# A change to a kernel

A Trainium2 kernel in raw Bass. Each change is traced through the code before it is run; then its result is given, and at the end why.

## The inputs

The reference program's inputs, by name, type and shape:

~~~text
x: float32 [16, 64, 512]
ctx_4096: float32 [16, 64, 512]
mask_1x1xSxS2_bk0: bool [1, 1, 64, 64]
L0_ffn_weight: float32 [512, 512]
L0_ffn_bias: float32 [512]
L0_ffn_centroids: float32 [64, 512]
L0_ffn_assignments: int32 [512]
L1_xattn_Wq: float32 [512, 4096]
L1_xattn_Wk: float32 [512, 1024]
L1_xattn_Wv: float32 [512, 1024]
L1_xattn_Wo: float32 [4096, 512]
L1_xattn_q_norm_w: float32 [128]
L1_xattn_k_norm_w: float32 [128]
L1_ffn_W: float32 [512, 512]
L1_ffn_b: float32 [512]
L1_ffn_A: float32 [64, 512]
L1_ffn_B: float32 [512, 64]
L1_ffn_gate_w: float32 [4, 512]
L1_ffn_gate_b: float32 [4]
L2_xattn_Wq: float32 [512, 4096]
L2_xattn_Wk: float32 [512, 1024]
L2_xattn_Wv: float32 [512, 1024]
L2_xattn_Wo: float32 [4096, 512]
L2_ffn_W_gate: float32 [1376, 512]
L2_ffn_W_up: float32 [1376, 512]
L2_ffn_W_down: float32 [512, 1376]
L3_ffn_gate_w: int32 [512, 1792]
L3_ffn_gate_z: int32 [4, 1792]
L3_ffn_gate_s: float32 [4, 1792]
L3_ffn_up_w: int32 [512, 1792]
L3_ffn_up_z: int32 [4, 1792]
L3_ffn_up_s: float32 [4, 1792]
L3_ffn_down_w: int32 [1792, 512]
L3_ffn_down_z: int32 [14, 512]
L3_ffn_down_s: float32 [14, 512]
~~~

## The kernel

This version passes the check below. Parts that the changes do not touch are left out, as marked.

~~~python
from contextlib import ExitStack
import numpy as np
import concourse.bass as bass
from concourse import mybir
F32 = mybir.dt.float32
F32R = mybir.dt.float32r
I32 = mybir.dt.int32
ALU = mybir.AluOpType
ACT = mybir.ActivationFunctionType
AX = mybir.AxisListType
P = 128
B, C, N = 16, 64, 512
D = N
KT = D // P
T = B * C
NT = T // P
# ... lines 17 to 24 left out
        self.eng, self.sem, self.count, self.turn = eng, sem, 0, 0
# ... lines 26 to 34 left out
        self.before, self.per, self.start = self.count, per, start
# ... lines 36 to 39 left out
        self.count = self.before + turns * self.per
# ... lines 41 to 67 left out
def context_attention(m):
    ph, nc = Phase(), m.nc
    SCALE = 1.0 / 8.0
    BODY = 4
    TURNS = NT // BODY
    STEPS = BODY * 2 * KT
# ... lines 74 to 83 left out
    mx, nbias, total, rtotal = (m.sb(f"l0_{n}", [P, STEPS]) for n in ("max", "nbias", "total", "rtotal"))
# ... lines 85 to 88 left out
    s_score, s_nbias, s_exp, s_rt = m.layer_sem("l0_scores"), m.layer_sem("l0_nbias"), m.layer_sem("l0_exp"), m.layer_sem("l0_rtotal")
    s_prob, s_probT, s_hi, s_lo = m.layer_sem("l0_probs"), m.layer_sem("l0_probT"), m.layer_sem("l0_probT_high"), m.layer_sem("l0_probT_low")
    s_out, s_add = m.layer_sem("l0_out"), m.layer_sem("l0_added")
    s_ord, s_ln, s_kv = m.layer_sem("l0_dve_order"), m.layer_sem("l0_stats_ready"), m.s_kv_ctx
# ... lines 93 to 131 left out
    def gpsimd(pool):
        pool.sem_inc(s_low, BODY)
        with pool.Fori(0, TURNS) as i:
# ... lines 135 to 149 left out
            for j in range(STEPS):
                pool.wait_ge(s_rt, i * STEPS + j + 1)
                pool.tensor_tensor(prob[:, j % 4, :], prob[:, j % 4, :], rtotal[:, j:j + 1].to_broadcast([P, D]), ALU.mult).then_inc(s_prob, 1)
                u, at = j // 8, j % 8
# ... lines 154 to 240 left out
class TileFeed:
    def __init__(self, m, name, layer):
# ... lines 243 to 246 left out
        self.s_xn, self.s_T = m.layer_sem(f"{name}_xn"), m.layer_sem(f"{name}_xn_turned")
        self.s_hi, self.s_lo = m.layer_sem(f"{name}_xT_high"), m.layer_sem(f"{name}_xT_low")
        self.s_used = m.layer_sem(f"{name}_xT_used")
    def normalise(self, ve, i, u):
        t = i * 2 + u
        ve.tensor_scalar(self.xn[:, u, :], self.m.x[:, bass.ds(t, 1), :].rearrange("p o n -> p (o n)"),
                         self.m.mean[:, bass.ds(t, 1)], self.m.rstd[:, bass.ds(t, 1)],
                         ALU.subtract, ALU.mult).then_inc(self.s_xn, 1)
    def low(self, ve, i, u):
        ve.wait_ge(self.s_hi, i * 2 + u + 1)
        ve.tensor_tensor(self.xT[1][:, u, :, :], self.ps[u][:, :].rearrange("p (k n) -> p k n", k=KT),
                         self.xT[0][:, u, :, :].bitcast(F32), ALU.subtract).then_inc(self.s_lo, 1)
    def high(self, act, i, u):
        act.wait_ge(self.s_T, i * 2 + u + 1)
        act.wait_ge(self.s_used, i * 2 + u + 1)
        act.activation(self.xT[0][:, u, :, :], self.ps[u][:, :].rearrange("p (k n) -> p k n", k=KT),
                       ACT.Copy).then_inc(self.s_hi, 1)
# ... lines 264 to 268 left out
def clustered_linear(m):
    ph = Phase()
    NC, THRESHOLD, SHARPNESS = 64, 0.01, 10.0
    feed = TileFeed(m, "c0", 0)
    raw = m.raw[:, 0:KT * D].rearrange("p (k n) -> p k n", k=KT)
    rawc = m.raw[:, KT * D:KT * (D + NC)].rearrange("p (k n) -> p k n", k=KT)
    w = [m.sb(f"c0_w_{h}", [P, KT, D], F32R) for h in ("high", "low")]
    cen = [m.sb(f"c0_centroids_{h}", [P, KT, NC], F32R) for h in ("high", "low")]
# ... lines 277 to 285 left out
    minef = m.sb("c0_partition_f", [NC, 1])
    onehot = m.sb("c0_onehot", [NC, D])
    chit = m.sb("c0_cluster_hit", [NC, 1])
    chitb = m.sb("c0_cluster_hit_wide", [NC, P])
    colsel = m.sb("c0_column_hit", [P, D])
# ... lines 291 to 299 stand in the diff
        sp.wait_ge(m.s_ln[1], 1)
        sp.dma_start(brow[:, :], m.d["c0_bias"]).then_inc(s_small, 16)
        sp.dma_start(owner[:, :], m.d["c0_owner"].to_broadcast([NC, D])).then_inc(s_small, 16)
    ph.sync = sync
# ... lines 304 to 322 stand in the diff
            for u in range(2):
                act.wait_ge(s_dense, i * 2 + u + 1)
                act.activation(dense[:, bass.ds(i * 2 + u, 1), :].rearrange("p o n -> p (o n)"), dense_ps[u][:, :], ACT.Copy).then_inc(s_densec, 1)
        act.wait_ge(s_shift, 1)
        act.activation(prob[:, :, :], prob[:, :, :], ACT.Exp, scale=SHARPNESS).then_inc(s_exp, 1)
        act.wait_ge(s_col, 1)
        act.activation(colsel[:, :], col_ps[:, :], ACT.Copy).then_inc(s_colc, 1)
    ph.scalar = scalar
    def vector(ve):
# ... lines 332 to 345 left out
        ve.tensor_tensor(prob[:, :, :], dots[:, :, :], wide(mx), ALU.subtract).then_inc(s_shift, 1)
        ve.wait_ge(s_exp, 1)
        order.link(ve.tensor_reduce(tot[:, :], prob[:, :, :], AX.X, ALU.add))
        order.link(ve.reciprocal(mx[:, :], tot[:, :]))
        order.link(ve.tensor_tensor(prob[:, :, :], prob[:, :, :], wide(mx), ALU.mult))
        ve.tensor_scalar(prob[:, :, :], prob[:, :, :], THRESHOLD, None, ALU.is_gt).then_inc(s_hits, 1)
# ... lines 352 to 358 stand in the diff
        order.link(ve.tensor_scalar(chit[:, :], count_ps[0:NC, 0:1], 0.5, None, ALU.is_gt))
        ve.tensor_copy(chitb[:, :], chit[:, 0:1].to_broadcast([NC, P])).then_inc(s_chit, 1)
        ve.wait_ge(s_colc, 1)
        ve.wait_ge(s_densec, NT)
        with ve.Fori(0, NT) as i:
# ... lines 364 to 367 left out
            ve.tensor_tensor(xt, xt, y, ALU.add).then_inc(s_add, 1)
            ve.wait_ge(s_add, i + 1)
            tile_stats(ve, order, m, i)
            order.end(NT)
        finish_stats(ve, order, m, m.s_ln[2])
# ... lines 373 to 391 stand in the diff
                pe.sem_inc(feed.s_used, 1)
        pe.wait_ge(s_hits, 1)
        for t in range(NT):
            last = pe.matmul(count_ps[0:NC, 0:1], prob[:, t, :], m.ones_col[:, :], start=(t == 0), stop=(t == NT - 1))
        last.then_inc(s_count, 1)
# ... lines 397 to 400 left out
def attention(m, rotary, n, layer):
    ph = Phase()
    G, HD, HG, KV = 8, 128, 4, 256
    STEPS = NT
    HALF = STEPS // 2
    HB = B // 2
# ... lines 407 to 413 left out
    else:
        qsq = m.sb(f"{n}_q_squared", [P, 2, HB, 2, P])
        xn = qsq[:, 0, 0:4, :, :].rearrange("p b h r -> p (b h r)").rearrange("p (u n) -> p u n", u=2)
    wq = [m.sb(f"{n}_wq_{h}", [P, KT, HG * HD], F32R) for h in ("high", "low")]
    wkv = [m.sb(f"{n}_wkv_{h}", [P, KT, KV], F32R) for h in ("high", "low")]
    wo = [m.sb(f"{n}_wo_{h}", [P, HG, D], F32R) for h in ("high", "low")]
    kn = m.sb(f"{n}_k", [P, 2, HD])
    kT = [m.sb(f"{n}_kT_{h}", [P, 2, P], F32R) for h in ("high", "low")]
# ... lines 422 to 424 left out
    o = [m.sb(f"{n}_heads_{h}", [P, HG, 2, C], F32R) for h in ("high", "low")]
    vark, rk, halfk, tmpk = (m.sb(f"{n}_k_{h}", [P, 2]) for h in ("var", "rms", "half", "tmp"))
    if not rotary:
        varq, rq, halfq, tmpq = (m.sb(f"{n}_q_{h}", [P, HALF, 4]) for h in ("var", "rms", "half", "tmp"))
        bitsq = m.sb(f"{n}_q_bits", [P, HALF, 4], I32)
    mx, nb, tot, rt = (m.sb(f"{n}_{h}", [P, 4]) for h in ("max", "nbias", "total", "rtotal"))
    q_ps, kv_ps, kT_ps, s_ps, pT_ps, o_ps, y_ps = m.ps[0:2], m.ps[2], m.ps[3], m.ps[4], m.ps[5], m.ps[6], m.ps[7]
    raw_wq = m.raw[:, 0:2048].rearrange("p (k n) -> p k n", k=KT)
    raw_wkv = m.raw[:, 2048:3072].rearrange("p (k n) -> p k n", k=KT)
    raw_wo = m.raw[:, 3072:5120].rearrange("p (k n) -> p k n", k=HG)
    S = lambda h: m.layer_sem(f"{n}_{h}")
    l_wq, l_wkv, l_wo = S("wq_loaded"), S("wkv_loaded"), S("wo_loaded")
    t_wq = S("wq_split")
    t_wkv, t_wkvl = S("wkv_high"), S("wkv_low")
    t_wo, t_wol = S("wo_high"), S("wo_low")
    s_xn, s_xT, s_xh, s_xl = S("xn"), S("xn_turned"), S("xT_high"), S("xT_low")
    s_q, s_qh, s_qsq, s_ql = S("q"), S("q_high"), S("q_squared"), S("q_low")
    s_kv, s_kss, s_kn, s_vh, s_vl = S("kv"), S("k_sums"), S("k_normed"), S("v_high"), S("v_low")
    s_kt, s_kth, s_ktl, s_rq = S("kT"), S("kT_high"), S("kT_low"), S("q_rms")
    s_s, s_nb, s_e, s_rt, s_pn = S("scores"), S("nbias"), S("exp"), S("rtotal"), S("probs")
    s_pt, s_pth, s_ptl = S("probT"), S("probT_high"), S("probT_low")
    s_pv, s_pv0, s_oh, s_ol, s_wo, s_add = S("heads"), S("heads_first_batch"), S("heads_high"), S("heads_low"), S("projected"), S("added")
    s_ord, s_vq, s_qs = S("dve_order"), S("q_var"), S("q_sums")
    s_th, s_mk, s_qc, s_qr = S("tanh"), S("masked"), S("q_cos_sin"), S("q_turned")
    if rotary:
# ... lines 450 to 453 left out
        maskT_in, maskT = m.sb(f"{n}_maskT_in", [C, C], mybir.dt.uint8), m.sb(f"{n}_maskT", [C, C])
        anyq, none = m.sb(f"{n}_any", [P, C]), m.sb(f"{n}_none", [P, 1])
        onesw = m.sb(f"{n}_ones", [C, P])
        s_tab, s_mT, s_any = S("tables_loaded"), S("maskT_ready"), S("any_key")
    else:
# ... lines 459 to 464 stand in the diff
        return g * 8 + c + 1
    def next_step(g, s, more):
        return (g, s + 1) if s + 1 < STEPS else (g + 1, 0) if more else None
    def before(g, s, back, first):
        return (g, s - back) if s >= back else None if first else (g - 1, s - back + STEPS)
    def next_chunk(g, s, more):
        return (g, 4 + s) if s < 4 else (g + 1, s - 4) if more else None
    def divide(eng, g, s):
        eng.wait_ge(s_rt, step(g, s))
        eng.tensor_tensor(prob[:, :, :], prob[:, :, :], rt[:, :].unsqueeze(2).broadcast_to([P, 4, KW]), ALU.mult).then_inc(s_pn, 1)
    def sync(sp):
        w_d = m.d[f"{n}_w"]
        if rotary:
            sp.wait_ge(m.s_ln[layer], 1)
            for dst, src in ((cosT, "cosT"), (sinT, "sinT"), (cosk, "cosk"), (sink, "sink")):
                sp.dma_start(dst[:, :], m.d[src]).then_inc(s_tab, 16)
# ... lines 481 to 483 left out
        else:
            sp.wait_ge(m.s_ln[layer], 1)
            sp.dma_start(nw[:, :], m.d[f"{n}_norm_w"]).then_inc(s_tab, 16)
        def loads(g):
            for dst, a, b, done in ((raw_wq, 0, 2048, l_wq), (raw_wkv, 2048, 3072, l_wkv), (raw_wo, 3072, 5120, l_wo)):
                src = (w_d[g] if isinstance(g, int) else w_d[bass.ds(g, 1)].rearrange("o p n -> (o p) n"))[:, a:b]
                yield m.raw[:, a:b], src, done
        for dst, src, done in loads(0):
            sp.dma_start(dst, src).then_inc(done, 16)
        with sp.Fori(0, G - 1) as g:
            for (dst, src, done), (split, per) in zip(loads(g + 1), ((t_wq, 2 * HG), (t_wkvl, 1), (t_wol, HG))):
                sp.wait_ge(split, (g + 1) * per)
                sp.dma_start(dst, src).then_inc(done, 16)
    ph.sync = sync
    def gpsimd(pool):
        def split_wq(g, h):
# ... lines 500 to 503 left out
            pool.tensor_tensor(wq[0][:, :, c], raw_wq[:, :, c], m.zero[:, 0:1].unsqueeze(2).broadcast_to([P, KT, HD]), ALU.add).then_inc(t_wq, 1)
            pool.wait_ge(t_wq, g * 2 * HG + 2 * h + 1)
            pool.tensor_tensor(wq[1][:, :, c], raw_wq[:, :, c], wq[0][:, :, c].bitcast(F32), ALU.subtract).then_inc(t_wq, 1)
        def low_wkv(g):
            pool.wait_ge(t_wkv, g + 1)
            pool.tensor_tensor(wkv[1][:, :, :], raw_wkv, wkv[0][:, :, :].bitcast(F32), ALU.subtract).then_inc(t_wkvl, 1)
        def low_wo(g, h):
            pool.wait_ge(t_wo, g * HG + h + 1)
            pool.tensor_tensor(wo[1][:, h, :], raw_wo[:, h, :], wo[0][:, h, :].bitcast(F32), ALU.subtract).then_inc(t_wol, 1)
# ... lines 513 to 527 left out
        def turn_q(g, c):
            half, h, k = c // 4, c % 4, c % 2
            qv = qa[:, k, :].rearrange("p (b r) -> p b r", b=HB)
            pool.wait_ge(s_qc, chunk(g, c))
            pool.tensor_tensor(qa[:, k, :], qa[:, k, :], qb[:, k, :], ALU.add).then_inc(s_qr, 1)
            pool.wait_ge(s_qh, chunk(g, c))
            dst = [a[:, half, :, h // 2, (h % 2) * C:(h % 2 + 1) * C] for a in q]
            pool.tensor_tensor(dst[1], qv, dst[0].bitcast(F32), ALU.subtract).then_inc(s_ql, 1)
        pool.wait_ge(m.s_ln[layer], 1)
# ... lines 537 to 549 left out
    def scalar(act):
        with act.Fori(0, NT // 2) as i:
            for u in range(2):
                act.wait_ge(s_xT, i * 2 + u + 1)
                act.activation(m.kvT[0][:, :, bass.ds((i * 2 + u) * P, P), 1], q_ps[u][:, :].rearrange("p (k t) -> p k t", k=KT),
                               ACT.Copy).then_inc(s_xh, 1)
        def high_q(g, c):
            half, h = c // 4, c % 4
# ... lines 558 to 561 left out
            else:
                act.wait_ge(s_q, chunk(g, c) + 8)
                src = q_ps[c % 2][:, :].rearrange("p (b r) -> p b r", b=HB)
                act.activation(dst, src, ACT.Copy).then_inc(s_qh, 1)
                act.activation(qsq[:, half, :, h // 2, (h % 2) * C:(h % 2 + 1) * C], src, ACT.Square).then_inc(s_qsq, 1)
        def kv_parts(g, s):
            act.wait_ge(s_kv, step(g, s) + STEPS)
            if not rotary:
# ... lines 570 to 572 left out
                src = kv_ps[:, :].rearrange("p (b w) -> p b w", b=2)[:, :, HD:KV]
# ... lines 574 to 598 left out
        def group(g, first=False, more=True):
            for s in range(STEPS):
                ahead, queries_of = next_step(g, s, more), next_chunk(g, s, more)
# ... lines 602 to 624 left out
                act.wait_ge(s_pt, step(g, s))
                act.activation(pT[0][:, 0:cols], pT_ps[:, 0:cols], ACT.Copy).then_inc(s_pth, 1)
# ... lines 627 to 642 left out
    def vector(ve):
        order = Order(ve, s_ord)
        with ve.Fori(0, NT // 2) as i:
            order.loop(i, 0)
            for u in range(2):
                t = i * 2 + u
                ve.tensor_scalar(xn[:, u, :], m.x[:, bass.ds(t, 1), :].rearrange("p o n -> p (o n)"),
                                 m.mean[:, bass.ds(t, 1)], m.rstd[:, bass.ds(t, 1)], ALU.subtract, ALU.mult).then_inc(s_xn, 1)
            for u in range(2):
                ve.wait_ge(s_xh, i * 2 + u + 1)
                ve.tensor_tensor(m.kvT[1][:, :, bass.ds((i * 2 + u) * P, P), 1], q_ps[u][:, :].rearrange("p (k t) -> p k t", k=KT),
                                 m.kvT[0][:, :, bass.ds((i * 2 + u) * P, P), 1].bitcast(F32), ALU.subtract).then_inc(s_xl, 1)
# ... lines 655 to 671 left out
        def low_q(g, c):
            half, h = c // 4, c % 4
            src = q_ps[c % 2][:, :].rearrange("p (b r) -> p b r", b=HB)
            if rotary:
                low, high = slice(0, C), slice(C, P)
                a, b = (t[:, c % 2, :].rearrange("p (b r) -> p b r", b=HB) for t in (qa, qb))
                ve.wait_ge(s_q, chunk(g, c) + 8)
                ve.wait_ge(s_ql, chunk(g, c) - 2 + 2)
                ve.tensor_tensor(a, src, cosT[:, :].unsqueeze(1).broadcast_to([P, HB, C]), ALU.mult)
                ve.tensor_tensor(b[low], src[high], sinT[high, :].unsqueeze(1).broadcast_to([C, HB, C]), ALU.mult)
                ve.tensor_tensor(b[high], src[low], sinT[low, :].unsqueeze(1).broadcast_to([C, HB, C]), ALU.mult).then_inc(s_qc, 1)
            else:
                dst = [a[:, half, :, h // 2, (h % 2) * C:(h % 2 + 1) * C] for a in q]
                ve.wait_ge(s_qsq, chunk(g, c))
                ve.tensor_tensor(dst[1], src, dst[0].bitcast(F32), ALU.subtract).then_inc(s_ql, 1)
        def norm_k(g, s):
            if rotary:
                ve.wait_ge(s_vh, step(g, s))
                ve.tensor_tensor(ka[:, :], kv_ps[:, 0:HD], cosk[:, :], ALU.mult)
                half = HD // 2
                ve.tensor_tensor(kb[:, 0:half], kv_ps[:, half:HD], sink[:, 0:half], ALU.mult)
                order.link(ve.tensor_tensor(kb[:, half:HD], kv_ps[:, 0:half], sink[:, half:HD], ALU.mult))
                ve.tensor_tensor(kn[:, 0, :], ka[:, :], kb[:, :], ALU.add).then_inc(s_kn, 1)
                ve.tensor_tensor(v[1][:, s % 2, 0, :], kv_ps[:, HD:KV], v[0][:, s % 2, 0, :].bitcast(F32), ALU.subtract).then_inc(s_vl, 1)
            else:
                ve.wait_ge(s_kss, step(g, s))
                order.link(ve.tensor_scalar(vark[:, :], vark[:, :], 1.0 / HD, EPS, ALU.mult, ALU.add))
                rsqrt(ve, order, rk[:, :], vark[:, :], m.bits[:, 0:2], halfk[:, :], tmpk[:, :])
                src = kv_ps[:, :].rearrange("p (b w) -> p b w", b=2)
                ve.wait_ge(s_vh, step(g, s))
                ve.tensor_tensor(kn[:, :, :], src[:, :, 0:HD], rk[:, :].unsqueeze(2).broadcast_to([P, 2, HD]), ALU.mult).then_inc(s_kn, 1)
                ve.tensor_tensor(v[1][:, s % 2, :, :], src[:, :, HD:KV], v[0][:, s % 2, :, :].bitcast(F32), ALU.subtract).then_inc(s_vl, 1)
        def low_kT(g, s):
            ve.wait_ge(s_kth, step(g, s))
            if rotary:
                ve.tensor_tensor(kT[1][:, 0, :], kT_ps[:, 0:P], kT[0][:, 0, :].bitcast(F32), ALU.subtract).then_inc(s_ktl, 1)
            else:
                ve.scalar_tensor_tensor(kT[1][:, :, :], kT_ps[:, 0:2 * P].rearrange("p (b t) -> p b t", b=2), wqk[:, 0:1],
# ... lines 710 to 716 stand in the diff
        def heads_low(g, s):
            ve.wait_ge(s_oh, step(g, s))
            ve.tensor_tensor(o[1][:, :, :, :].rearrange("p h b r -> p b h r"),
                             o_ps[:, :].rearrange("p (b h r) -> p b h r", b=2, h=HG),
                             o[0][:, :, :, :].rearrange("p h b r -> p b h r").bitcast(F32), ALU.subtract).then_inc(s_ol, 1)
        def add(g, s):
            ve.wait_ge(s_wo, step(g, s) + STEPS)
            ve.tensor_tensor(m.x[:, s, :], m.x[:, s, :], y_ps[:, :], ALU.add).then_inc(s_add, 1)
            if isinstance(g, int) and g == G - 1:
                ve.wait_ge(s_add, step(g, s))
                tile_stats(ve, order, m, s)
        def group(g, first=False, more=True):
            for s in range(STEPS):
                ahead, queries_of = next_step(g, s, more), next_chunk(g, s, more)
                if not rotary:
                    ve.wait_ge(s_s, step(g, s))
                    order.link(ve.tensor_reduce(mx[:, :], s_ps[:, :].rearrange("p (j k) -> p j k", j=4), AX.X, ALU.max))
                    ve.scalar_tensor_tensor(nb[:, :], mx[:, :], -1.0, rq[:, s % HALF, :], ALU.mult, ALU.mult).then_inc(s_nb, 1)
                else:
                    ve.wait_ge(s_th, step(g, s))
# ... lines 737 to 741 left out
                ve.wait_ge(s_e, step(g, s))
                if rotary:
                    order.link(ve.tensor_reduce(tot[:, :], prob[:, :, :], AX.X, ALU.add))
                ve.reciprocal(rt[:, :], tot[:, :]).then_inc(s_rt, 1)
                if rotary:
                    divide(ve, g, s)
                    if queries_of:
                        low_q(*queries_of)
# ... lines 750 to 754 left out
                ve.wait_ge(s_pth, step(g, s))
                ve.tensor_tensor(pT[1][:, 0:cols], pT_ps[:, 0:cols], pT[0][:, 0:cols].bitcast(F32), ALU.subtract).then_inc(s_ptl, 1)
# ... lines 757 to 779 left out
    def tensor(pe):
# ... lines 781 to 789 left out
        if rotary:
            pe.sem_inc(s_ql, 2)
            pe.wait_ge(s_mT, 2)
            pe.matmul(kT_ps[:, 0:C], onesw[:, :], maskT[:, :], start=True, stop=True).then_inc(s_any, 1)
# ... lines 794 to 796 left out
        def queries(g, c):
            half, h = c // 4, c % 4
            if c < 4:
                pe.wait_ge(t_wq, g * 2 * HG + 2 * h + 2)
            if c >= 2 or not (isinstance(g, int) and g == 0):
                pe.wait_ge(s_qc if rotary else s_ql, chunk(g, c - 2))
            for k in range(KT):
                last = products(pe, q_ps[c % 2][:, :], [w[:, k, h * HD:(h + 1) * HD] for w in wq],
                                [a[:, k, half * 512:(half + 1) * 512, 1] for a in m.kvT], first=(k == 0), last=(k == KT - 1))
            last.then_inc(s_q, 1)
        def keys_values(g, s):
            if s == 0:
                pe.wait_ge(t_wkvl, g + 1)
            if s or not (isinstance(g, int) and g == 0):
                pe.wait_ge(s_vl, step(g, s - 1))
# ... lines 812 to 820 left out
                                        [a[:, k, r, :].rearrange("p r j -> p (r j)") for a in m.kvT],
                                        [w[:, k, :] for w in wkv], first=(k == 0), last=(k == KT - 1))
            last.then_inc(s_kv, 1)
        def turn_keys(g, s):
            pe.wait_ge(s_kn, step(g, s))
# ... lines 826 to 847 stand in the diff
                    at = (hp * 2 + b) if rotary else (b * 2 + hp)
                    last = products(pe, s_ps[:, at * KW:(at + 1) * KW], [a[:, s // 4, 2 * (s % 4) + b, hp, :] for a in q],
                                    [a[:, 0, b * C:(b + 1) * C] if rotary else a[:, b, :] for a in kT])
            last.then_inc(s_s, 1)
        def turn_probs(g, s):
            pe.wait_ge(s_pn, step(g, s))
            for j in range(2 if rotary else 4):
                src = prob[:, 2 * j:2 * j + 2, :].rearrange("p b k -> p (b k)") if rotary else prob[:, j, :]
                last = pe.transpose(pT_ps[:, j * P:(j + 1) * P], src, m.ident[:, :])
            last.then_inc(s_pt, 1)
        def heads(g, s):
            pe.wait_ge(s_vl, step(g, s))
            pe.wait_ge(s_ptl, step(g, s))
            for b in range(2):
                if rotary:
                    r = slice(b * C, (b + 1) * C)
                    if b:
                        pe.wait_ge(s_pv0, step(g, s))
# ... lines 866 to 872 left out
        def project(g, s, heads):
            if heads[0] == 0:
                pe.wait_ge(s_ol, step(g, s))
                if s or not (isinstance(g, int) and g == 0):
                    pe.wait_ge(s_add, step(g, s - 1))
            for h in heads:
                if s == 0:
                    pe.wait_ge(t_wol, g * HG + h + 1)
                last = products(pe, y_ps[:, :], [a[:, h, :, :].rearrange("p b r -> p (b r)") for a in o],
                                [w[:, h, :] for w in wo], first=(h == 0), last=(h == HG - 1))
            if heads[-1] == HG - 1:
                last.then_inc(s_wo, 1)
        def group(g, first=False, more=True):
            for s in range(STEPS):
                ahead, last_step, queries_of = next_step(g, s, more), before(g, s, 1, first), next_chunk(g, s, more)
                scores(g, s)
                if queries_of and rotary:
                    queries(*queries_of)
                if ahead:
                    keys_values(*ahead)
                if queries_of and not rotary:
                    queries(*queries_of)
                turn_probs(g, s)
                if last_step:
# ... lines 897 to 915 stand in the diff
        group(G - 1, more=False)
        project(G - 1, STEPS - 1, range(HG))
    ph.tensor = tensor
    return ph
def latent_attention(m):
    return attention(m, False, "a1", 2)
def rotary_attention(m):
    return attention(m, True, "a2", 4)
def ranked_linear(m):
    ph = Phase()
    RANKS, RG = (0, 8, 16, 32, 64), 68
    MR = RANKS[-1]
    feed = TileFeed(m, "r1", 3)
    raw = m.raw[:, 0:KT * D].rearrange("p (k n) -> p k n", k=KT)
    rawa = m.raw[:, KT * D:KT * (D + RG)].rearrange("p (k n) -> p k n", k=KT)
    w = [m.sb(f"r1_w_{h}", [P, KT, D], F32R) for h in ("high", "low")]
    ag = [m.sb(f"r1_a_gate_{h}", [P, KT, RG], F32R) for h in ("high", "low")]
    rawb = m.sb("r1_b_raw", [MR + 1, D])
    bb = [m.sb(f"r1_b_{h}", [MR + 1, D], F32R) for h in ("high", "low")]
    gb = m.sb("r1_gate_b", [P, 4])
    sc, eq, cum, ex = (m.sb(f"r1_{n}", [P, 2, 4]) for n in ("scores", "is_best", "taken", "exp"))
    best, nbest, total, top, weight = (m.sb(f"r1_{n}", [P, 2]) for n in ("best", "nbest", "total", "top", "weight"))
    ranked = m.sb("r1_ranked", [P, 2, P])
# ... lines 939 to 951 stand in the diff
    def gpsimd(pool):
        pool.wait_ge(m.s_ln[3], 1)
# ... lines 954 to 970 stand in the diff
            for u in range(2):
                act.wait_ge(s_nb, i * 2 + u + 1)
                act.activation(ex[:, u, :], sc[:, u, :], ACT.Exp, bias=nbest[:, u:u + 1], accum_out=total[:, u:u + 1]).then_inc(s_ex, 1)
            for u in range(2):
                act.wait_ge(s_rT, i * 2 + u + 1)
                act.activation(rT[0][0:MR, u, :], rT_ps[u][0:MR, 0:P], ACT.Copy).then_inc(s_rh, 1)
    ph.scalar = scalar
    def vector(ve):
        order = Order(ve, s_ord)
        ve.wait_ge(s_small, 32)
        order.link(ve.memset(cum[:, :, :], 0.0))
        order.link(ve.memset(ranked[:, :, :], 0.0))
        with ve.Fori(0, NT // 2) as i:
# ... lines 984 to 988 left out
            for u in range(2):
# ... lines 990 to 992 left out
                ve.tensor_scalar(nbest[:, u:u + 1], best[:, u:u + 1], -1.0, None, ALU.mult).then_inc(s_nb, 1)
# ... lines 994 to 1008 left out
            for u in range(2):
                ve.wait_ge(s_rh, i * 2 + u + 1)
                ve.tensor_tensor(rT[1][0:MR, u, :], rT_ps[u][0:MR, 0:P], rT[0][0:MR, u, :].bitcast(F32), ALU.subtract).then_inc(s_rl, 1)
# ... lines 1012 to 1015 left out
                ve.wait_ge(s_add, i * 2 + u + 1)
                tile_stats(ve, order, m, i * 2 + u)
            order.end(NT // 2)
        finish_stats(ve, order, m, m.s_ln[4])
# ... lines 1020 to 1042 stand in the diff
            pe.wait_ge(s_y, i * 2 + 2)
            pe.sem_inc(feed.s_used, 2)
    ph.tensor = tensor
    return ph
def gated(m, n, layer, full, rest, quantised):
    ph = Phase()
    TURNS = full // 2
    HALF = T // 2
# ... lines 1051 to 1054 left out
    act_out, hid = m.sb(f"{n}_silu", [P, 2, HALF]), m.sb(f"{n}_hidden", [P, 2, HALF])
    hs = [m.sb(f"{n}_hidden_{h}", [P, 2, T], F32R) for h in ("high", "low")]
    raw = [m.raw[:, u * W3:(u + 1) * W3] for u in range(2)]
    if quantised:
        raw = [r.bitcast(I32) for r in raw]
        zero, scale = m.sb(f"{n}_zero", [P, 2, W3], I32), m.sb(f"{n}_scale", [P, 2, W3])
        wf = m.sb(f"{n}_weight", [P, 2, W3])
    src = (lambda u: wf[:, u, :]) if quantised else (lambda u: raw[u])
    xT_ps, g_ps, u_ps, y_ps = m.ps[0:2], m.ps[0:2], m.ps[2:4], m.ps[4:8]
    S = lambda h: m.layer_sem(f"{n}_{h}")
    s_w, s_taken = [S(f"w_loaded_{u}") for u in range(2)], S("w_taken")
    s_wf, s_gh, s_gl, s_dh, s_dl = S("dequantised"), S("gate_up_high"), S("gate_up_low"), S("down_high"), S("down_low")
    s_d0 = S("minus_zero")
    s_xn, s_xT, s_xh, s_xl = S("xn"), S("xn_turned"), S("xT_high"), S("xT_low")
    s_gate, s_up, s_silu, s_hid, s_hh, s_hl = S("gate"), S("up"), S("silu"), S("hidden"), S("hidden_high"), S("hidden_low")
# ... lines 1070 to 1076 stand in the diff
            for u in range(2):
                t = i * 2 + u
                sp.wait_ge(s_taken, t + 1)
                one = lambda name: m.d[f"{n}_{name}"][bass.ds(t, 1)]
                sp.dma_start(raw[u], one("w").rearrange("o p n -> (o p) n")).then_inc(s_w[u], 16)
                if quantised:
                    sp.dma_start(zero[:, u, :], one("zero").to_broadcast([P, W3])).then_inc(s_w[u], 16)
                    sp.dma_start(scale[:, u, :], one("scale").to_broadcast([P, W3])).then_inc(s_w[u], 16)
        if rest:
            sp.wait_ge(s_taken, 2 * TURNS + 1)
            sp.dma_start(m.raw[:, 0:2 * KT * rest], m.d[f"{n}_rest_gate_up"]).then_inc(s_w[0], 16)
            sp.dma_start(m.raw[0:rest, GU:W3], m.d[f"{n}_rest_down"]).then_inc(s_w[0], 16)
    ph.sync = sync
    def gpsimd(pool):
        pool.wait_ge(m.s_ln[layer], 1)
        pool.sem_inc(s_taken, 2)
        def tile(i, u, width, prows):
# ... lines 1094 to 1096 left out
            pool.tensor_tensor(wgu[1][:, u, 0:gu], src(u)[:, 0:gu], wgu[0][:, u, 0:gu].bitcast(F32), ALU.subtract).then_inc(s_gl, 1)
            pool.wait_ge(s_dh, t + 1)
            pool.tensor_tensor(wd[1][0:prows, u, :], src(u)[0:prows, GU:W3], wd[0][0:prows, u, :].bitcast(F32), ALU.subtract).then_inc(s_dl, 1)
# ... lines 1100 to 1102 left out
        with pool.Fori(0, TURNS) as i:
            for u in range(2):
                tile(i, u, P, P)
        if rest:
            tile(TURNS, 0, rest, rest)
    ph.gpsimd = gpsimd
    def scalar(act):
        with act.Fori(0, NT // 2) as i:
            for u in range(2):
                act.wait_ge(s_xT, i * 2 + u + 1)
                act.activation(m.kvT[0][:, :, bass.ds((i * 2 + u) * P, P), 1], xT_ps[u][:, :].rearrange("p (k t) -> p k t", k=KT),
                               ACT.Copy).then_inc(s_xh, 1)
        def high_gate_up(i, u, width, loaded):
# ... lines 1116 to 1119 left out
            else:
                act.wait_ge(s_w[u], loaded)
            act.wait_ge(s_up, 2 * t + 1)
            act.activation(wgu[0][:, u, 0:gu], src(u)[:, 0:gu], ACT.Copy).then_inc(s_gh, 1)
        def high_down(i, u, prows):
            act.wait_ge(s_y, i * NT + 1)
            act.activation(wd[0][0:prows, u, :], src(u)[0:prows, GU:W3], ACT.Copy).then_inc(s_dh, 1)
        def silu(i, u, rows):
            t = i * 2 + u
            for h in range(2):
# ... lines 1130 to 1132 left out
                act.activation(hs[0][0:rows, u, h * HALF:(h + 1) * HALF], hid[0:rows, h, :], ACT.Copy).then_inc(s_hh, 1)
# ... lines 1134 to 1151 left out
    def vector(ve):
        order = Order(ve, s_ord)
        def dequantise(i, u):
            t = i * 2 + u
            ve.wait_ge(s_w[u], (i + 1) * 16 * PER)
# ... lines 1157 to 1159 left out
            ve.tensor_tensor(wf[:, u, :], raw[u], zero[:, u, :], ALU.subtract).then_inc(s_d0, 1)
            ve.wait_ge(s_d0, t + 1)
            ve.tensor_tensor(wf[:, u, :], wf[:, u, :], scale[:, u, :], ALU.mult).then_inc(s_wf, 1)
        def hidden(i, u, rows):
            t = i * 2 + u
            for h in range(2):
# ... lines 1166 to 1169 left out
                ve.tensor_tensor(hs[1][0:rows, u, h * HALF:(h + 1) * HALF], hid[0:rows, h, :],
                                 hs[0][0:rows, u, h * HALF:(h + 1) * HALF].bitcast(F32), ALU.subtract).then_inc(s_hl, 1)
# ... lines 1172 to 1178 left out
        with ve.Fori(0, NT // 2) as i:
            for u in range(2):
                t = i * 2 + u
                ve.tensor_scalar(xn[:, u, :], m.x[:, bass.ds(t, 1), :].rearrange("p o n -> p (o n)"),
                                 m.mean[:, bass.ds(t, 1)], m.rstd[:, bass.ds(t, 1)], ALU.subtract, ALU.mult).then_inc(s_xn, 1)
            for u in range(2):
                ve.wait_ge(s_xh, i * 2 + u + 1)
                ve.tensor_tensor(m.kvT[1][:, :, bass.ds((i * 2 + u) * P, P), 1], xT_ps[u][:, :].rearrange("p (k t) -> p k t", k=KT),
                                 m.kvT[0][:, :, bass.ds((i * 2 + u) * P, P), 1].bitcast(F32), ALU.subtract).then_inc(s_xl, 1)
# ... lines 1188 to 1203 left out
        ve.wait_ge(s_add, NT * (TURNS + (1 if rest else 0)))
        if last_layer:
            ve.tensor_copy(m.mean[:, :], m.mean_var[:, :, 0]).then_inc(m.s_ln[8], 1)
# ... lines 1207 to 1209 left out
    def tensor(pe):
# ... lines 1211 to 1243 left out
        with pe.Fori(0, TURNS) as i:
# ... lines 1245 to 1248 left out
        if rest:
            gate_up(TURNS, 0, rest, peeled=True)
            down(TURNS, rest, (0,))
# ... lines 1252 to 1257 left out
def linear_attention(m):
# ... lines 1259 to 1267 left out
    mx, nb, tot, rt = (m.sb(f"n3_{h}", [P, 2]) for h in ("max", "nbias", "total", "rtotal"))
    rden = m.sb("n3_rden", [P, 2, D])
    y = m.sb("n3_y", [P, 2, D])
    blocks = m.sb("n3_blocks", [P, P])
    blocks_r = m.sb("n3_blocks_r", [P, P], F32R)
# ... lines 1273 to 1279 stand in the diff
    def sync(sp):
        sp.wait_ge(m.s_ln[6], 1)
        sp.dma_start(blocks[:, :], m.d["blocks"]).then_inc(s_blk, 16)
        ctx_d = m.d["ctx"].rearrange("(t p) n -> p t n", p=P)
        with sp.Fori(0, NT // 2) as i:
            for u in range(2):
                sp.wait_ge(s_ek, i * 2 + u + 1)
                sp.dma_start(ctx_raw[:, u, :], ctx_d[:, bass.ds(i * 2 + u, 1), :].rearrange("p o n -> p (o n)")).then_inc(s_c[u], 16)
    ph.sync = sync
    def gpsimd(pool):
        with pool.Fori(0, NT // 2) as i:
            for u in range(2):
                pool.wait_ge(s_qh, i * 2 + u + 1)
                pool.tensor_tensor(qs[1][:, u, :], eq[:, u, :], qs[0][:, u, :].bitcast(F32), ALU.subtract).then_inc(s_ql, 1)
            for u in range(2):
                pool.wait_ge(s_kvh, i * 2 + u + 1)
                pool.tensor_tensor(kv[1][:, u, :], kvm[:, u, :], kv[0][:, u, :].bitcast(F32), ALU.subtract).then_inc(s_kvl, 1)
    ph.gpsimd = gpsimd
    def scalar(act):
        act.sem_inc(s_ek, 2)
        act.wait_ge(m.s_ln[6], 1)
        with act.Fori(0, NT // 2) as i:
            for u in range(2):
                act.wait_ge(s_nb, i * 2 + u + 1)
                act.activation(ek[:, u, :], ctx_raw[:, u, :], ACT.Exp, bias=nb[:, u:u + 1], accum_out=tot[:, u:u + 1]).then_inc(s_ek, 1)
# ... lines 1305 to 1307 left out
            for u in range(2):
                act.wait_ge(s_eq, i * 2 + u + 1)
                act.activation(qs[0][:, u, :], eq[:, u, :], ACT.Copy).then_inc(s_qh, 1)
            for u in range(2):
                act.wait_ge(s_kt, i * 2 + u + 1)
                act.activation(ekT[0][:, u, :, :], kT_ps[u][:, :].rearrange("p (k c) -> p k c", k=KT), ACT.Copy).then_inc(s_kh, 1)
            for u in range(2):
                act.wait_ge(s_kvm, i * 2 + u + 1)
                act.activation(kv[0][:, u, :], kvm[:, u, :], ACT.Copy).then_inc(s_kvh, 1)
    ph.scalar = scalar
    def vector(ve):
# ... lines 1319 to 1321 left out
        with ve.Fori(0, NT // 2) as i:
            order.loop(i, 2 * 4)
            for u in range(2):
                ve.wait_ge(s_c[u], (i + 1) * 16)
                order.link(ve.tensor_reduce(mx[:, u:u + 1], ctx_raw[:, u, :], AX.X, ALU.max))
                ve.tensor_scalar(nb[:, u:u + 1], mx[:, u:u + 1], -1.0, None, ALU.mult).then_inc(s_nb, 1)
            for u in range(2):
                t = i * 2 + u
                ve.tensor_scalar(xn[:, u, :], m.x[:, bass.ds(t, 1), :].rearrange("p o n -> p (o n)"),
                                 m.mean[:, bass.ds(t, 1)], m.rstd[:, bass.ds(t, 1)], ALU.subtract, ALU.mult).then_inc(s_xn, 1)
            for u in range(2):
                ve.wait_ge(s_ek, i * 2 + u + 3)
                order.link(ve.reciprocal(rt[:, u:u + 1], tot[:, u:u + 1]))
            for u in range(2):
                ve.wait_ge(s_kh, i * 2 + u + 1)
                ve.tensor_tensor(ekT[1][:, u, :, :], kT_ps[u][:, :].rearrange("p (k c) -> p k c", k=KT),
                                 ekT[0][:, u, :, :].bitcast(F32), ALU.subtract).then_inc(s_kl, 1)
# ... lines 1339 to 1357 left out
    def tensor(pe):
        pe.wait_ge(s_blkr, 1)
        with pe.Fori(0, NT // 2) as i:
            for u in range(2):
                pe.wait_ge(s_ek, i * 2 + u + 3)
                for k in range(KT):
                    last = pe.transpose(kT_ps[u][:, k * P:(k + 1) * P], ek[:, u, k * P:(k + 1) * P], m.ident[:, :])
                last.then_inc(s_kt, 1)
# ... lines 1366 to 1369 left out
            for u in range(2):
                pe.wait_ge(s_kl, i * 2 + u + 1)
# ... lines 1372 to 1381 left out
class Memory:
    def __init__(self, nc, ctx, dram):
# ... lines 1384 to 1394 left out
        self.half, self.tmp = keep("rsqrt_half", [P, 16]), keep("rsqrt_tmp", [P, 16])
        self.ps = [ctx.enter_context(nc.psum_tensor(f"bank{i}", [P, 512], F32)) for i in range(8)]
        self.s_ident = self.sem("ident_loaded")
        self.s_ln = {k: self.sem(f"l{k}_stats_ready") for k in range(1, len(LAYERS) + 1)}
        self.s_kv_ctx = self.sem("kvT_ctx_ready")
        self.s_left = [self.sem(f"layer_{k}_left") for k in range(len(LAYERS) - 2)]
        self.s_cleared, self.s_stored = self.sem("layer_semaphores_cleared"), self.sem("stored")
# ... lines 1402 to 1408 stand in the diff
    def sem(self, name):
        return self.ctx.enter_context(self.nc.semaphore(name))
    def layer_sem(self, name):
        sem = self.layer_sems[-1].enter_context(self.nc.semaphore(name))
        self.own[-1].append(sem)
        return sem
# ... lines 1415 to 1420 left out
def build(nc, dram, out):
    with ExitStack() as ctx:
# ... lines 1423 to 1437 left out
        def _(sp):
            for k, layer in enumerate(layers):
                if k >= 2:
                    sp.wait_ge(s_left[k - 2], 5)
                    for sem in m.own[k - 2]:
                        sp.sem_clear(sem)
# ... lines 1444 to 1447 left out
            sp.wait_ge(m.s_ln[len(LAYERS)], 1)
# ... lines 1449 to 1454 left out
        def _(ve):
            ve.memset(m.ones_row[:, :].bitcast(F32), 1.0).then_inc(m.s_ones, 1)
            ve.memset(m.ones_col[:, :], 1.0).then_inc(m.s_ones, 1)
            ve.memset(m.zero[:, :], 0.0).then_inc(m.s_ones, 1)
            run(ve, lambda layer: layer.vector)
        @block.gpsimd
        def _(pool):
            pool.wait_ge(m.s_ones, 3)
            run(pool, lambda layer: layer.gpsimd)
        @block.tensor
        def _(pe):
            pe.wait_ge(m.s_ones, 3)
# ... lines 1467 to 1498 left out
    last = lambda w: w[:, edge:].reshape(KT, P, -1).transpose(1, 0, 2).reshape(P, -1)
# ... lines 1500 to 1519 left out
~~~

## The check

Each version is built for the chip and then run in the instruction-level simulator with its race detector on. The run must end, and the outputs must be finite and agree with the reference within bounds. A version can fail by a data race, a semaphore race, a deadlock, NaN or inf, wrong values, a read of memory that it has not written, or a refusal by the build. The simulator fills memory that was never written with NaN and refuses most reads of bytes that still belong to an earlier tile.

## Change 1, to the kernel above

~~~diff
--- before.py
+++ after.py
@@ -291,9 +291,9 @@
     dot_ps, dense_ps, count_ps, col_ps = m.ps[2:4], m.ps[4:6], m.ps[6], m.ps[7]
     s_w, s_small, s_split, s_iota = m.layer_sem("c0_w_loaded"), m.layer_sem("c0_small_loaded"), m.layer_sem("c0_split"), m.layer_sem("c0_iota")
     s_dots, s_dotc, s_dense, s_densec = m.layer_sem("c0_dots_ready"), m.layer_sem("c0_dots_out"), m.layer_sem("c0_dense_ready"), m.layer_sem("c0_dense_out")
+    s_wh = m.layer_sem("c0_weights_high")
     s_ord, s_shift, s_exp, s_hits = m.layer_sem("c0_dve_order"), m.layer_sem("c0_shifted"), m.layer_sem("c0_exp"), m.layer_sem("c0_hits")
     s_count, s_chit, s_col, s_colc, s_add = m.layer_sem("c0_count"), m.layer_sem("c0_chit"), m.layer_sem("c0_col"), m.layer_sem("c0_col_out"), m.layer_sem("c0_added")
-    m.s_raw_free[1] = s_split
     def sync(sp):
         sp.dma_start(raw, m.d["c0_w"].rearrange("(k p) n -> p k n", p=P)).then_inc(s_w, 16)
         sp.dma_start(rawc, m.d["c0_centroids"].rearrange("(k p) n -> p k n", p=P)).then_inc(s_w, 16)
@@ -304,19 +304,21 @@
     def gpsimd(pool):
         pool.wait_ge(m.s_ln[1], 1)
         pool.iota(mine[:, :], [[0, 1]], base=0, channel_multiplier=1).then_inc(s_iota, 1)
-        pool.wait_ge(s_w, 32)
-        pool.tensor_copy(w[0][:, :, :], raw).then_inc(s_split, 1)
-        pool.tensor_copy(cen[0][:, :, :], rawc).then_inc(s_split, 1)
-        pool.wait_ge(s_split, 2)
+        pool.wait_ge(s_wh, 1)
+        pool.tensor_tensor(cen[1][:, :, :], rawc, cen[0][:, :, :].bitcast(F32), ALU.subtract).then_inc(s_split, 1)
+        pool.wait_ge(s_wh, 2)
         pool.tensor_tensor(w[1][:, :, :], raw, w[0][:, :, :].bitcast(F32), ALU.subtract).then_inc(s_split, 1)
-        pool.tensor_tensor(cen[1][:, :, :], rawc, cen[0][:, :, :].bitcast(F32), ALU.subtract).then_inc(s_split, 1)
         pool.wait_ge(s_small, 32)
         pool.tensor_copy(bias[0][:, :], brow[:, :]).then_inc(s_split, 1)
-        pool.wait_ge(s_split, 5)
+        pool.wait_ge(s_split, 3)
         pool.tensor_tensor(bias[1][:, :], brow[:, :], bias[0][:, :].bitcast(F32), ALU.subtract).then_inc(s_split, 1)
         pool.tensor_copy(ownerf[:, :], owner[:, :]).then_inc(s_split, 1)
     ph.gpsimd = gpsimd
     def scalar(act):
+        act.wait_ge(m.s_ln[1], 1)
+        act.wait_ge(s_w, 32)
+        act.activation(cen[0][:, :, :], rawc, ACT.Copy).then_inc(s_wh, 1)
+        act.activation(w[0][:, :, :], raw, ACT.Copy).then_inc(s_wh, 1)
         with act.Fori(0, NT // 2) as i:
             for u in range(2):
                 feed.high(act, i, u)
@@ -352,7 +354,7 @@
         ve.wait_ge(s_hits, 1)
         order.link(ve.tensor_reduce(qsel[:, :], prob[:, :, :], AX.X, ALU.max))
         ve.wait_ge(s_iota, 1)
-        ve.wait_ge(s_split, 7)
+        ve.wait_ge(s_split, 5)
         order.link(ve.tensor_copy(minef[:, :], mine[:, :]))
         ve.tensor_scalar(onehot[:, :], ownerf[:, :], minef[:, 0:1], None, ALU.is_equal).then_inc(s_chit, 1)
         ve.wait_ge(s_count, 1)
@@ -373,19 +375,21 @@
     ph.vector = vector
     def tensor(pe):
         pe.sem_inc(feed.s_used, 2)
-        pe.wait_ge(s_split, 6)
         with pe.Fori(0, NT // 2) as i:
             for u in range(2):
                 feed.turn(pe, i, u)
             for u in range(2):
                 pe.wait_ge(feed.s_lo, i * 2 + u + 1)
+                pe.wait_ge(s_split, 1)
                 for k in range(KT):
                     last = products(pe, dot_ps[u][:, 0:NC], [a[:, u, k, :] for a in feed.xT], [c[:, k, :] for c in cen],
                                     first=(k == 0), last=(k == KT - 1))
                 last.then_inc(s_dots, 1)
+                pe.wait_ge(s_split, 2)
                 for k in range(KT):
                     products(pe, dense_ps[u][:, :], [a[:, u, k, :] for a in feed.xT], [c[:, k, :] for c in w],
                              first=(k == 0), last=False)
+                pe.wait_ge(s_split, 4)
                 pe.matmul(dense_ps[u][:, :], m.ones_row[:, :], bias[0][:, :], start=False, stop=False)
                 pe.matmul(dense_ps[u][:, :], m.ones_row[:, :], bias[1][:, :], start=False, stop=True).then_inc(s_dense, 1)
                 pe.wait_ge(s_dense, i * 2 + u + 1)
@@ -459,6 +463,7 @@
         nw = m.sb(f"{n}_norm_w", [P, 2])
         wqk = m.sb(f"{n}_norm_w_product", [P, 1])
         s_tab = S("norm_w_loaded")
+    m.raw_taken = [(t_wq, G * 2 * HG), (t_wkvl, G)]
     def step(g, s):
         return g * STEPS + s + 1
     def chunk(g, c):
@@ -710,7 +715,7 @@
                                         kT[0][:, :, :].bitcast(F32), ALU.mult, ALU.subtract).then_inc(s_ktl, 1)
         def norm_q(g, half):
             ve.wait_ge(s_qs, g * 2 + half + 1)
-            src = kT_ps[:, 2 * P:2 * P + 4 * HALF].rearrange("p (s j) -> p s j", j=4)
+            src = s_ps[:, 0:4 * HALF].rearrange("p (s j) -> p s j", j=4)
             ve.tensor_scalar(varq[:, :, :], src, 1.0 / HD, EPS, ALU.mult, ALU.add).then_inc(s_vq, 1)
             ve.wait_ge(s_vq, g * 2 + half + 1)
             rsqrt(ve, order, rq[:, :, :], varq[:, :, :], bitsq[:, :, :], halfq[:, :, :], tmpq[:, :, :])
@@ -826,22 +831,22 @@
             if rotary:
                 pe.transpose(kT_ps[:, 0:P], kn[:, 0, :], m.ident[:, :]).then_inc(s_kt, 1)
             else:
-                if s % HALF == 1:
-                    pe.wait_ge(s_vq, g * 2 + s // HALF + 1)
                 for b in range(2):
                     last = pe.transpose(kT_ps[:, b * P:(b + 1) * P], kn[:, b, :], m.ident[:, :])
                 last.then_inc(s_kt, 1)
-        def query_sums(g, half):
-            pe.wait_ge(s_qsq, chunk(g, 4 * half + 3))
-            pe.wait_ge(s_ktl, step(g, 4 * half))
-            for s in range(HALF):
-                for j in range(4):
-                    at = 2 * P + 4 * s + j
-                    last = pe.matmul(kT_ps[:, at:at + 1], qsq[:, half, 2 * s + j // 2, j % 2, :], m.ones_col[:, :], start=True, stop=True)
-            last.then_inc(s_qs, 1)
+        def query_sums(g, half, of):
+            if of == 0:
+                pe.wait_ge(s_qsq, chunk(g, 4 * half + 3))
+            for j in range(4):
+                at = 4 * of + j
+                last = pe.matmul(s_ps[:, at:at + 1], qsq[:, half, 2 * of + j // 2, j % 2, :], m.ones_col[:, :], start=True, stop=True)
+            if of == HALF - 1:
+                last.then_inc(s_qs, 1)
         def scores(g, s):
             if s % 4 == 0:
                 pe.wait_ge(s_ql, chunk(g, 4 * (s // 4) + 3) + (2 if rotary else 0))
+                if not rotary:
+                    pe.wait_ge(s_vq, g * 2 + s // HALF + 1)
             pe.wait_ge(s_ktl, step(g, s))
             for b in range(2):
                 for hp in range(2):
@@ -897,19 +902,24 @@
                     project(*last_step, (0, 1))
                 if ahead:
                     turn_keys(*ahead)
-                if last_step:
+                if not rotary and s % HALF == HALF - 1 and queries_of:
+                    of = (g, 1) if s < HALF else (g + 1, 0)
+                    query_sums(*of, 0)
+                    project(*last_step, (2,))
+                    query_sums(*of, 1)
+                    query_sums(*of, 2)
+                    project(*last_step, (3,))
+                    query_sums(*of, 3)
+                elif last_step:
                     project(*last_step, (2, 3))
-                if not rotary and s == HALF - 1:
-                    query_sums(g, 1)
-                if not rotary and s == STEPS - 1 and more:
-                    query_sums(g + 1, 0)
                 heads(g, s)
         for c in range(4):
             queries(0, c)
         keys_values(0, 0)
         turn_keys(0, 0)
         if not rotary:
-            query_sums(0, 0)
+            for of in range(HALF):
+                query_sums(0, 0, of)
         group(0, first=True)
         with pe.Fori(1, G - 1) as g:
             group(g)
@@ -939,13 +949,15 @@
     rT = [m.sb(f"r1_rankedT_{h}", [MR + 1, 2, P], F32R) for h in ("high", "low")]
     hg_ps, y_ps, rT_ps = m.ps[2:4], m.ps[4:6], m.ps[6:8]
     S = lambda h: m.layer_sem(f"r1_{h}")
-    s_w, s_small, s_split, s_init = S("w_loaded"), S("small_loaded"), S("split"), S("init")
+    s_w, s_small, s_split, s_init, s_wh = S("w_loaded"), S("small_loaded"), S("split"), S("init"), S("weights_high")
     s_hg, s_nb, s_ex, s_rk, s_rT, s_rh, s_rl = S("hg"), S("nbest"), S("exp"), S("ranked"), S("rankedT"), S("rankedT_high"), S("rankedT_low")
     s_y, s_add, s_ord = S("y"), S("added"), S("dve_order")
     def sync(sp):
-        sp.wait_ge(m.s_ln[3], 1)
+        for taken, count in m.raw_taken:
+            sp.wait_ge(taken, count)
         sp.dma_start(raw, m.d["r1_w"].rearrange("(k p) n -> p k n", p=P)).then_inc(s_w, 16)
         sp.dma_start(rawa, m.d["r1_a_gate"].rearrange("(k p) n -> p k n", p=P)).then_inc(s_w, 16)
+        sp.wait_ge(m.s_ln[3], 1)
         sp.dma_start(rawb[:, :], m.d["r1_b"]).then_inc(s_small, 16)
         sp.dma_start(gb[:, :], m.d["r1_gate_b"].to_broadcast([P, 4])).then_inc(s_small, 16)
     ph.sync = sync
@@ -954,17 +966,20 @@
         for h, value in ((0, 1.0), (1, 0.0)):
             pool.memset(rT[h][MR:MR + 1, :, :].bitcast(F32), value).then_inc(s_init, 1)
         pool.wait_ge(s_init, 2)
-        pool.wait_ge(s_w, 32)
-        pool.wait_ge(s_small, 32)
-        pool.tensor_copy(ag[0][:, :, :], rawa).then_inc(s_split, 1)
-        pool.tensor_copy(w[0][:, :, :], raw).then_inc(s_split, 1)
-        pool.tensor_copy(bb[0][:, :], rawb[:, :]).then_inc(s_split, 1)
-        pool.wait_ge(s_split, 3)
+        pool.wait_ge(s_wh, 1)
         pool.tensor_tensor(ag[1][:, :, :], rawa, ag[0][:, :, :].bitcast(F32), ALU.subtract).then_inc(s_split, 1)
+        pool.wait_ge(s_wh, 2)
         pool.tensor_tensor(w[1][:, :, :], raw, w[0][:, :, :].bitcast(F32), ALU.subtract).then_inc(s_split, 1)
+        pool.wait_ge(s_wh, 3)
         pool.tensor_tensor(bb[1][:, :], rawb[:, :], bb[0][:, :].bitcast(F32), ALU.subtract).then_inc(s_split, 1)
     ph.gpsimd = gpsimd
     def scalar(act):
+        act.wait_ge(m.s_ln[3], 1)
+        act.wait_ge(s_w, 32)
+        act.activation(ag[0][:, :, :], rawa, ACT.Copy).then_inc(s_wh, 1)
+        act.activation(w[0][:, :, :], raw, ACT.Copy).then_inc(s_wh, 1)
+        act.wait_ge(s_small, 32)
+        act.activation(bb[0][:, :], rawb[:, :], ACT.Copy).then_inc(s_wh, 1)
         with act.Fori(0, NT // 2) as i:
             for u in range(2):
                 feed.high(act, i, u)
@@ -1020,23 +1035,25 @@
     ph.vector = vector
     def tensor(pe):
         pe.sem_inc(feed.s_used, 2)
-        pe.wait_ge(s_split, 6)
         pe.wait_ge(s_init, 2)
         with pe.Fori(0, NT // 2) as i:
             for u in range(2):
                 feed.turn(pe, i, u)
             for u in range(2):
                 pe.wait_ge(feed.s_lo, i * 2 + u + 1)
+                pe.wait_ge(s_split, 1)
                 for k in range(KT):
                     last = products(pe, hg_ps[u][:, 0:RG], [a[:, u, k, :] for a in feed.xT], [c[:, k, :] for c in ag],
                                     first=(k == 0), last=(k == KT - 1))
                 last.then_inc(s_hg, 1)
+            pe.wait_ge(s_split, 2)
             for u in range(2):
                 for k in range(KT):
                     products(pe, y_ps[u][:, :], [a[:, u, k, :] for a in feed.xT], [c[:, k, :] for c in w],
                              first=(k == 0), last=False)
                 pe.wait_ge(s_rk, i * 8 + u * 4 + 4)
                 pe.transpose(rT_ps[u][:, 0:P], ranked[:, u, :], m.ident[:, :]).then_inc(s_rT, 1)
+            pe.wait_ge(s_split, 3)
             for u in range(2):
                 pe.wait_ge(s_rl, i * 2 + u + 1)
                 products(pe, y_ps[u][:, :], [a[:, u, :] for a in rT], [b[:, :] for b in bb], first=False, last=True).then_inc(s_y, 1)
@@ -1070,7 +1087,6 @@
     s_y, s_add, s_ord = S("y"), S("added"), S("dve_order")
     last_layer = layer + 1 == 8
     PER = 3 if quantised else 1
-    units = 2 * TURNS + (1 if rest else 0)
     def sync(sp):
         sp.wait_ge(m.s_ln[layer], 1)
         with sp.Fori(0, TURNS) as i:
@@ -1273,7 +1289,7 @@
     kT_ps, kv_ps, den_ps, y_ps = m.ps[0:2], m.ps[2:4], m.ps[4:6], m.ps[6:8]
     S = lambda h: m.layer_sem(f"n3_{h}")
     s_blk, s_c = S("blocks_loaded"), [S(f"ctx_loaded_{u}") for u in range(2)]
-    s_nb, s_ek, s_rt, s_kt, s_kh, s_kl = S("nbias"), S("k_exp"), S("rtotal"), S("kT"), S("kT_high"), S("kT_low")
+    s_nb, s_ek, s_kt, s_kh, s_kl = S("nbias"), S("k_exp"), S("kT"), S("kT_high"), S("kT_low")
     s_kv, s_kvm, s_kvh, s_kvl = S("kv"), S("kv_masked"), S("kv_high"), S("kv_low")
     s_xn, s_eq, s_qh, s_ql = S("xn"), S("q_exp"), S("q_high"), S("q_low")
     s_den, s_y, s_ord, s_add, s_blkr = S("den"), S("y"), S("dve_order"), S("added"), S("blocks_ready")
@@ -1402,7 +1418,7 @@
         self.raw = keep("raw_weights", [P, 5120])
         self.ones_row, self.ones_col = keep("ones_row", [1, P], F32R), keep("ones_col", [P, 1])
         self.zero = keep("zero", [P, 1])
-        self.s_raw_free, self.s_ones = {}, self.sem("ones")
+        self.s_ones = self.sem("ones")
         self.own = [[]]
     def sb(self, name, shape, dt=F32):
         return self.layer.enter_context(self.nc.sbuf_tensor(name, shape, dt))
~~~

### Trace

1. The hunks in order.
 - c0 names: adds `s_wh`, drops `m.s_raw_free[1]`.
 - c0 gpsimd/scalar: the high halves `cen[0]`, `w[0]` move to ScalarE; `s_split` now ends at 5.
 - c0 vector: waits for 5 instead of 7.
 - c0 tensor: one wait of 6 becomes waits of 1, 2 and 4.
 - attention: sets `m.raw_taken`; `norm_q` reads `s_ps[:, 0:16]` (bank 4) instead of `kT_ps`.
 - attention tensor: `query_sums` is cut into four parts in bank 4; the `s_vq` wait moves from `turn_keys` to `scores`.
 - group: sums are interleaved with `project` parts (2,) and (3,).
 - r1: raw loads wait on `m.raw_taken`; high halves move to ScalarE with `s_wh`; `s_split` ends at 3.
 - `units`, the n3 `s_rt` and `s_raw_free` are removed.

2. c0 counts. GpSimd raises `s_split` for cen[1] (1), w[1] (2), bias[0] (3), then waits 3, then bias[1] (4), ownerf (5). Is each operand ready? The cen low part waits `s_wh` 1, the w low part waits 2, so PE's waits of 1 and 2 cover both halves of each pair. PE's wait of 4 covers both biases. VectorE's 5 covers `ownerf`. Every wait is reachable, and the counts agree.

3. New c0 ScalarE operands. `activation` Copy reads SBUF raw and writes SBUF F32R, a form already used by `feed.high` for its output. It waits `s_ln[1]` and `s_w` 32, the sum of two DMAs, and only the full 32 is used. That satisfies the Trainium skill's DMA page on counting two transfers on one semaphore. `w[0]` and `cen[0]` have one writer each.

4. Does PE in c0 now start too early? `feed.turn` formerly followed the `s_split` wait, which carried `s_ln[1]`. The lines of `turn` and the start of `vector` are left out; `s_xn` is raised by VectorE, which ran `finish_stats` of the previous layer in its program. The printed code gives no path around it.

5. Bank 4 reuse, group g, step 3. PE order is `scores(g,3)`, `keys_values`, `queries(g,7)`, `turn_probs(g,3)`, `project(g,2,(0,1))`, `turn_keys`, `query_sums(g,1,0)`. Can the sums overwrite scores still being read? VectorE reads `s_ps` for the max before `s_nb`. It waits `s_e` before `rt`; `divide` waits `s_rt` and raises `s_pn`; `turn_probs` waits `s_pn` at step(g,3). The lines of the exp are left out, but `s_e` is its signal. Both readers are behind that chain.

6. Can the next scores overwrite sums before `norm_q` reads them? `scores(g,4)` waits `s_vq >= 2g+2`; `norm_q(g,1)` raises it from the instruction that reads bank 4. For step 0 of g+1 the wait is 2g+3, raised by `norm_q(g+1,0)`. At the start, `scores(0,0)` waits 1, after the four prologue sums. This also keeps the engines apart in the bank, as the PSUM page of the Trainium skill requires.

7. Could that wait deadlock? VectorE at step 4 waits `s_s` and then uses `rq` for `nb` immediately, so `norm_q(g,1)` has to stand before that `s_s` wait. Its own input, `s_qs`, is raised by the sums of step 3. The calling lines are left out; the dataflow needs this order already.

8. The `s_qsq` wait now comes before `project(2,)`. It needs ScalarE's Square for chunk (g,7), whose matmuls PE issued earlier in the step. ScalarE's copy waits `s_q`, not `s_wo`. The order on ScalarE is partly left out; no printed edge leads back to `project`.

9. Edges of the interleaving. At s=7 with more, `queries_of` is (g+1,3) and `of` is (g+1,0), chunk 3: matching. For the last group's s=7 `queries_of` is None and the `elif` projects (2,3). First group s=3 has `last_step` (0,2). `s_wo` rises once, in the (3,) part. The y group stays open in bank 7 while the sums use `start=True` in bank 4, so the bits cleared belong to another bank.

10. `qsq` reuse. Half 1 is rewritten by `high_q(g+1,4)`, behind `s_q` of matmuls issued after the sums. TensorE matmuls complete in program order, as the TensorE page of the Trainium skill states. Half 0 goes the same way. The dropped `s_ktl` and `turn_keys` waits kept the sums and their read apart from the turned keys in the bank of `kT_ps`, which the sums no longer use.

11. r1 counts. `s_wh` gives ag (1), w (2), bb (3); `s_split` gives 1, 2, 3. PE waits match use, and `s_init` 2 remains. `raw` plus `rawa` spans 4 × 580 = 2320 columns, inside wq (0 to 2048) and wkv (2048 to 3072). `t_wq` ends at 8 × 2 × 4 = 64 and `t_wkvl` at 8, exactly the counts stored. The last low parts follow the last high parts, so all readers of those columns are done.

12. Which semaphores does `m.raw_taken` hold? It is read inside `sync`, at emission. `layers` is enumerated by every engine and holds phases, so all were presumably built first, and `rotary_attention` (layer 4) overwrote the list. Is layer 3 then waiting on layer 4's `t_wq`? As separate semaphores that is a hang, because SP issues a2's loads later.

13. Against it: `sem_clear` of `m.own[k - 2]` shows that layer k takes over the semaphores of layer k-2. a1 and a2 run the same function, with `l_wq, l_wkv, l_wo, t_wq, t_wkv, t_wkvl` as first allocations. A free list that hands out the lowest or most recently freed first gives both the same physical semaphores, and layer 2's values (64 and 8) stand until SP's clear at k=4. The allocator and the construction lines are left out, so this remains the open risk.

14. Removed names: no printed line uses `units`, the n3 `s_rt` or `s_raw_free`.

15. Weighing. Data ordering closes in every changed place; the riskiest new memory access, the sums in bank 4, is closed by `pe.wait_ge(s_vq, g * 2 + s // HALF + 1)` and `s_pn`. The only candidate failure is a hang from late binding of `m.raw_taken`, which semaphore reuse between layers 2 and 4 may well make harmless. A pass is the likelier forecast, with a hang second.

Verdict before the run: it passes the check (chance of passing: 66 in 100).

### Result

The version deadlocked.

~~~text
DeadlockException: Deadlock detected!
simulate(): machine quiescent with 21 timeline(s) still parked — deadlock:
  core 0 I-10192: parked on SemWait { wait: SyncWait { sync_type: semaphore, id: 210, ant_name: Some("r1_xn"), wait_mode: sem_ge_reg, wait_value: None, wait_reg: Some("PE_tmp_10189") }, receive_overhead_ns: 29 }
  core 0 I-1428: parked on SemWait { wait: SyncWait { sync_type: semaphore, id: 215, ant_name: Some("r1_w_loaded"), wait_mode: sem_ge_imm, wait_value: Some(32), wait_reg: None }, receive_overhead_ns: 8 }
  core 0 I-197: parked on SemWait { wait: SyncWait { sync_type: semaphore, id: 233, ant_name: Some("a2_wq_split"), wait_mode: sem_ge_imm, wait_value: Some(64), wait_reg: None }, receive_overhead_ns: 0 }
  core 0 I-4810: parked on SemWait { wait: SyncWait { sync_type: semaphore, id: 216, ant_name: Some("r1_small_loaded"), wait_mode: sem_ge_imm, wait_value: Some(32), wait_reg: None }, receive_overhead_ns: 7 }
[cut]
~~~

## Trying a fix

Step 12 found it: `a2_wq_split` >= 64 parks I-197, leaving `r1_w_loaded` short of 32. The name shows layer 4's list, which step 13 hoped harmless. A repair can bind layer 2's list while `ranked_linear` is constructed, before `rotary_attention` replaces it.

~~~diff
--- before.py
+++ after.py
@@ -936,4 +936,5 @@
     RANKS, RG = (0, 8, 16, 32, 64), 68
     MR = RANKS[-1]
+    raw_taken = m.raw_taken
     feed = TileFeed(m, "r1", 3)
     raw = m.raw[:, 0:KT * D].rearrange("p (k n) -> p k n", k=KT)
@@ -954,5 +955,5 @@
     s_y, s_add, s_ord = S("y"), S("added"), S("dve_order")
     def sync(sp):
-        for taken, count in m.raw_taken:
+        for taken, count in raw_taken:
             sp.wait_ge(taken, count)
         sp.dma_start(raw, m.d["r1_w"].rearrange("(k p) n -> p k n", p=P)).then_inc(s_w, 16)
~~~

With phases likely constructed in layer order, the local name keeps a1's `t_wq` and `t_wkvl`, which end at 64 and 8, and SP clears layer 2's semaphores only at k = 4, after these waits. The early load fills columns 0 to 2319 of `m.raw`, whose a1 readers are finished by then. What remains is a fault in r1 or later layers that the hang hid, such as the bank 4 or ScalarE changes under rotary; none shows in the printed lines. Chance of passing: 88 in 100.

The patched version passed the check.

The run bears out the cause and the order of construction, which the forecast guessed from left-out lines with "likely"; the patched version was not run on a chip. The patch cures the fault and gives up nothing: SP still issues r1's loads into `m.raw` ahead of its `m.s_ln[3]` wait. The pass covers the hunks together, so none is proven alone. No other printed line reads `m.raw_taken`. The forecast's worry about bank 4 or ScalarE changes under rotary was misplaced: the new sums and the moved `s_vq` wait are used only where `not rotary` holds, and the ScalarE hunks are in `clustered_linear` and `ranked_linear`.

## Why change 1 failed

An attribute such as `m.raw_taken` that is read inside a nested function such as `sync` is looked up when that function runs, at emission. `attention` assigns `m.raw_taken` while a phase is constructed, so its second call had already replaced the first call's pair. Before the change the same loads waited on `m.s_ln[3]`, an entry keyed by layer that no later layer overwrites. A chip would hang too, since SP waits for increments that need weights which the same SP program loads only after that wait; this follows from the code and was not run on a chip.

The trace in hindsight. Step 12 found the real cause and its consequence. Step 13 then talked it away by assuming that a1 and a2 receive the same physical semaphores with layer 2's values still in them. The quoted clear does not support that. `sp.wait_ge(s_left[k - 2], 5)` followed by `sp.sem_clear(sem)` for `m.own[k - 2]` runs at k=4, behind layer 3's part of the SP program. It shows that SP clears layer 2's semaphores before it goes on to layer 4, not that layer 3 may wait under layer 4's handles. Equality of ids rested on an allocator's order that no line prints. The code that should have settled the forecast is the pairing of an assignment in `attention`'s body with a read inside the nested `sync`.

Step 11 called 64 and 8 the right counts; the numbers hold, but for a1's semaphores, which the loop did not name. Step 15 weighed a specific hang below a guess about reuse.

To carry over. When a change passes semaphores or other values between layers through a shared attribute, check whether the reader takes it while building its phase or inside a function emitted later, after another layer has overwritten it.
